# A change to a kernel

A Trainium2 kernel in raw Bass. Each change is traced through the code before it is run; then its result is given, and at the end why.

## The inputs

From the reference program:

~~~python
kernel_name = 'mk_early_fusion_embed_d4_tok_img1024_r4_ca3ba5'
~~~

The reference program's inputs, by name, type and shape:

~~~text
x: float32 [16, 3, 96, 96]
x_txt: int32 [16, 32]
L0_tok_W: float32 [256, 768]
L0_tok_b: float32 [256]
L0_tok_cls_token: float32 [1, 1, 256]
L0_tok_pos_embedding: float32 [1, 37, 256]
L0_txt_emb: float32 [8000, 256]
L0_txt_pos_emb: float32 [1024, 256]
L0_txt_A_diag: float32 [4, 64]
L0_txt_B: float32 [4, 256, 64]
L0_txt_C: float32 [4, 64, 256]
L0_txt_D: float32 [4, 256, 256]
L0_txt_w1: float32 [4, 256, 1024]
L0_txt_b1: float32 [4, 1024]
L0_txt_w2: float32 [4, 1024, 256]
L0_txt_b2: float32 [4, 256]
L0_txt_ln1_s: float32 [4, 256]
L0_txt_ln1_b: float32 [4, 256]
L0_txt_ln2_s: float32 [4, 256]
L0_txt_ln2_b: float32 [4, 256]
L0_txt_lnf_s: float32 [256]
L0_txt_lnf_b: float32 [256]
L0_attn_norm_w: float32 [256]
L0_attn_norm_b: float32 [256]
L0_attn_in_proj_w: float32 [1024, 256]
L0_attn_conv_w: float32 [512, 1, 4]
L0_attn_conv_b: float32 [512]
L0_attn_x_proj_w: float32 [33, 512]
L0_attn_dt_w: float32 [512, 1]
L0_attn_dt_b: float32 [512]
L0_attn_A_log: float32 [512, 16]
L0_attn_D_skip: float32 [512]
L0_attn_out_proj_w: float32 [256, 512]
L0_ffn_router_w0: float32 [256, 32]
L0_ffn_wg0: float32 [32, 256, 128]
L0_ffn_wu0: float32 [32, 256, 128]
L0_ffn_wd0: float32 [32, 128, 256]
L0_ffn_router_w1: float32 [256, 32]
L0_ffn_wg1: float32 [32, 256, 128]
L0_ffn_wu1: float32 [32, 256, 128]
L0_ffn_wd1: float32 [32, 128, 256]
L1_attn_c_attn_w: float32 [256, 768]
L1_attn_c_attn_b: float32 [768]
L1_attn_c_proj_w: float32 [256, 256]
L1_attn_c_proj_b: float32 [256]
L1_ffn_fast_b: float32 [16, 16]
L1_ffn_w_fc: float32 [1024, 256]
L1_ffn_w_proj: float32 [256, 1024]
L1_ffn_u: float32 [1024, 16]
L1_ffn_v: float32 [16, 256]
L1_ffn_gate: float32 []
L2_attn_Wq_w: float32 [256, 256]
L2_attn_Wq_b: float32 [256]
L2_attn_Wk_w: float32 [256, 256]
L2_attn_Wk_b: float32 [256]
L2_attn_Wv_w: float32 [256, 256]
L2_attn_Wv_b: float32 [256]
L2_attn_Wo_w: float32 [256, 256]
L2_attn_Wo_b: float32 [256]
L2_ffn_ln_gamma: float32 [256]
L2_ffn_ln_beta: float32 [256]
L2_ffn_fc1_q: int32 [256, 1024]
L2_ffn_fc1_scales: float32 [2, 1024]
L2_ffn_fc1_bias: float32 [1024]
L2_ffn_fc2_q: int32 [1024, 256]
L2_ffn_fc2_scales: float32 [8, 256]
L2_ffn_fc2_bias: float32 [256]
L3_attn_Wq: float32 [256, 256]
L3_attn_bq: float32 [256]
L3_attn_Wk: float32 [256, 256]
L3_attn_bk: float32 [256]
L3_attn_Wv: float32 [256, 256]
L3_attn_bv: float32 [256]
L3_attn_Wo: float32 [256, 256]
L3_attn_bo: float32 [256]
L3_ffn_router_w: float32 [8, 256]
L3_ffn_w1: float32 [256, 2048]
L3_ffn_w2: float32 [2048, 256]
~~~

## The kernel

This version passes the check below. Parts that the changes do not touch are left out, as marked.

~~~python
from contextlib import ExitStack, contextmanager
import numpy as np
import concourse.bass as bass
from concourse import mybir
ALU = mybir.AluOpType
ACT = mybir.ActivationFunctionType
F32 = mybir.dt.float32
BF16 = mybir.dt.bfloat16
I32 = mybir.dt.int32
AX_X = mybir.AxisListType.X
P = 128
D = 256
# ... lines 13 to 130 left out
def keep_warm(nc, m, bank, products):
    for _ in range(products):
        nc.tensor.matmul(m.bank(bank), m.ident_bf[:, :], m.pick[:, 0:BANK], start=True, stop=True)
def layernorm(nc, m, src, dst, chunks, gamma=None, beta=None, fold=None, work=None, ahead=None, vectors=None,
# ... lines 135 to 145 left out
    with stage(nc, "mean_ready", "centred", "squared", "var_ready", "std_ready", "inv_ready", "scaled", "normed",
# ... lines 147 to 165 left out
        def products(pe):
# ... lines 167 to 191 left out
            keep_warm(nc, m, 7, 5)
# ... lines 193 to 204 left out
        def _(pe):
# ... lines 206 to 227 left out
            for c in range(n_ch):
                keep_warm(nc, m, 7, 2)
                variance(c)
                if c:
                    keep_warm(nc, m, 7, 1)
                    spread_out(c - 1)
            keep_warm(nc, m, 7, 2)
# ... lines 235 to 1004 left out
    before = flat1[:, 3840:3840 + wide_n]
# ... lines 1006 to 1251 left out
def combine(nc, m, blocks):
# ... lines 1253 to 1268 left out
    with stage(nc, "diag_ready", "used", "sum_taken", "step", "inverse_ready", "divided", "summed", "scaled",
               "mid_ready", "mid_taken", "turned", "turned_taken") as (
            block, diag_ready, used, sum_taken, step, inverse_ready, divided, summed, scaled, mid_ready, mid_taken,
# ... lines 1272 to 1294 left out
        def _(dve):
# ... lines 1296 to 1316 left out
                w, tmp, _, _ = layers[i]
                link(nc.vector.tensor_tensor(tmp, tmp, w, ALU.subtract))
                nc.vector.tensor_tensor(tmp, w, tmp, ALU.add).then_inc(summed, 1)
            def gated_rank():
                for c in range(2):
                    dve.wait_ge(mid_ready, c + 1)
                    nc.vector.tensor_scalar(mid[:, c * BANK:(c + 1) * BANK], m.bank(6 + c, BANK, 16),
                                            m.vec[0:16, VEC["gate"][0]:VEC["gate"][0] + 1], None,
                                            ALU.mult).then_inc(mid_taken, 1)
            def take_up(g):
                dve.wait_ge(turned, g + 1)
                k, c = divmod(g, 2)
                nc.vector.tensor_copy(w1[:, k, c * BANK:(c + 1) * BANK], m.bank(2 + g)).then_inc(turned_taken, 1)
            def take_down(g):
                dve.wait_ge(turned, 5 + g)
                nc.vector.tensor_copy(w2[:, 2 * g:2 * g + 2, :].rearrange("p k n -> p (k n)"), m.bank(2 + g))
            def weights_beside(t):
                if t == 0:
                    gated_rank()
                    round_rows(0)
                elif t == 1:
                    add_latent(0)
                elif t == 2:
                    round_rows(1)
                elif t == 3:
                    add_latent(1)
                elif t < 8:
                    take_up(t - 4)
                else:
                    take_down(t - 8)
            dve.wait_ge(m.landed["ternary"], 16 * 5)
            row_scales(0)
            for n in range(4):
                diagonal(n)
            row_scales(1)
            for t in range(NROWT):
                if t + 1 < NROWT:
                    for n in range(4 * t + 4, 4 * t + 8):
                        diagonal(n)
                dve.wait_ge(used, 4 * (t + 1))
                out = m.h[:, :, t * ROWT:(t + 1) * ROWT]
                nc.vector.tensor_tensor(out, out, m.ps[:, (t % 2) * BANK:(t % 2) * BANK + KD * ROWT].rearrange(
                    "p (k n) -> p k n", k=KD), ALU.add).then_inc(sum_taken, 1)
                weights_beside(t)
        @block.tensor
        def _(pe):
            def turn_up(g):
                k, c = divmod(g, 2)
                for i in range(4):
                    j = 4 * c + i
                    to = m.ps[:, (2 + g) * BANK + i * P:(2 + g) * BANK + (i + 1) * P]
                    nc.tensor.matmul(to, tmp_fc[:, j, k * P:(k + 1) * P], m.ident[:, :], start=True, stop=False)
                    ins = nc.tensor.matmul(to, v[:, k * P:(k + 1) * P], mid[:, j * P:(j + 1) * P], start=False,
                                           stop=True)
                ins.then_inc(turned, 1)
            def turn_down(g):
                pe.wait_ge(turned_taken, g + 1)
                for i in range(2):
                    for j in range(2):
                        to = m.ps[:, (2 + g) * BANK + (2 * i + j) * P:(2 + g) * BANK + (2 * i + j + 1) * P]
                        ins = nc.tensor.transpose(to, tmp_proj[:, j, (2 * g + i) * P:(2 * g + i + 1) * P],
                                                  m.ident[:, :])
                ins.then_inc(turned, 1)
            def weights_beside(t):
                if t == 3:
                    pe.wait_ge(mid_taken, 2)
                    pe.wait_ge(scaled, 1)
                if t == 7:
                    pe.wait_ge(scaled, 2)
                if 3 <= t < 7:
                    turn_up(t - 3)
                elif 7 <= t < 11:
                    turn_down(t - 7)
            pe.wait_ge(m.landed["ternary"], 16 * 5)
            for c in range(2):
                nc.tensor.matmul(m.bank(6 + c, BANK, 16), fast_b, u[:, c * BANK:(c + 1) * BANK], start=True,
                                 stop=True).then_inc(mid_ready, 1)
            for t in range(NROWT):
                if t >= 2:
                    pe.wait_ge(sum_taken, t - 1)
# ... lines 1397 to 1402 stand in the diff
                        ins = nc.tensor.matmul(m.ps[:, to:to + ROWT], got[n % ring][:, k * P:(k + 1) * P],
                                               diag[n % 8], start=q == 0 and k == 0, stop=q == 3,
                                               skip_group_check=True)
                    ins.then_inc(used, 1)
                weights_beside(t)
def ternary_weights(m):
    return (m.wb[:, 0:2048].rearrange("p (k n) -> p k n", k=KD), m.wb[:, 2048:4096].rearrange("p (k n) -> p k n", k=8))
def value_room(m):
    return m.big1[:, :, :].rearrange("p a b -> p (a b)")[0:SEQ, 4 * N:4 * N + BATCH * D].rearrange(
        "p (b n) -> p b n", b=BATCH)
def value_rows(nc, m, w_v, v):
    banks = (3, 4, 5, 0)
    def multiply(pe, normed, rows_ready, rows_taken):
        for b in range(BATCH):
            if b >= 4:
                pe.wait_ge(rows_taken, b - 3)
            for k in range(KD):
                ins = nc.tensor.matmul(m.bank(banks[b % 4], D, SEQ), m.xn[:, k, b * SEQ:(b + 1) * SEQ], w_v(k),
                                       start=k == 0, stop=k == KD - 1)
            ins.then_inc(rows_ready, 1)
    def take(act, normed, rows_ready, rows_taken):
        for b in range(BATCH):
            act.wait_ge(rows_ready, b + 1)
            nc.scalar.copy(v[:, b, :], m.bank(banks[b % 4], D, SEQ)).then_inc(rows_taken, 1)
    return ("rows_ready", "rows_taken"), multiply, take, None
def attend(nc, m, mask, v_bias, topk):
    q, k = m.big1[:, 0:2, :], m.big1[:, 2:4, :]
    v = value_room(m)
    flat2 = m.big2[:, :, :].rearrange("p a b -> p (a b)")
    used = [0]
    def room(rows, n, copies):
        start = used[0]
        used[0] += n * copies
        return [flat2[0:rows, start + i * n:start + (i + 1) * n] for i in range(copies)]
    q_out = room(P, QSET, 2)
    PAIR = 2 * HD
    v_out = room(SEQ, HPC * PAIR, 2)
    turned_sb = room(SEQ, HPC * SEQ, 2)
    score = room(P, NQT * SEQ, 4)
    left = room(P, NHARD * SEQ, 2)
    top8 = [a.rearrange("p (j r e) -> p j r e", j=NHARD, r=TOPK // 8) for a in room(P, NHARD * TOPK, 2)]
    head_of = m.head_of[:, :]
    row_max, row_sum = room(P, 8, 4), room(P, 8, 4)
    att = m.s3
    easy = 2 * SEQ
    tile3 = lambda a: a.rearrange("p (j n) -> p j n", n=SEQ)
    wide = lambda a: a.unsqueeze(2).broadcast_to([P, NQT, SEQ])
    steps, ROUND = 2 * BATCH, 4
    def value(i, r, more=0):
        return i * ROUND + (r + more)
    def wait(eng, sem, i, r, more):
        n = value(i, r, more)
        if not (isinstance(n, int) and n <= 0):
            eng.wait_ge(sem, n)
    def batch(i, r):
        return bass.ds((i * 2 + r // 2) * SEQ, SEQ)
    def rounds(eng, step, lead=2):
        for t in range(-lead, ROUND):
            step(t // ROUND, t % ROUND)
        with eng.Fori(1, steps // ROUND - 1) as i:
            for r in range(ROUND):
                step(i, r)
        for t in range(steps - ROUND, steps + 1):
            step(t // ROUND, t % ROUND)
    def has(i, r, more):
        n = value(i, r, more)
        return not isinstance(n, int) or 0 <= n < steps
    def shifted_by(i, r, more):
        return i + (r + more) // ROUND, (r + more) % ROUND
    with stage(nc, "cleared", "q_out_ready", "v_out_ready", "scores_ready", "scores_taken", "shifted", "exp_ready",
               "weights_ready", "turned", "turned_taken", "out_ready", "out_taken", "shift_step",
               "divide_step", "total_ready") as (
            block, cleared, q_out_ready, v_out_ready, scores_ready, scores_taken, shifted, exp_ready, weights_ready,
            turned, turned_taken, out_ready, out_taken, shift_step, divide_step,
            total_ready):
        @block.gpsimd
        def _(pool):
            for c in range(2):
                nc.gpsimd.memset(q_out[c], 0.0)
                nc.gpsimd.memset(v_out[c], 0.0).then_inc(cleared, 1)
# ... lines 1483 to 2047 left out
~~~

## The check

Each version is built for the chip and then run in the instruction-level simulator with its race detector on. The run must end, and the outputs must be finite and agree with the reference within bounds. A version can fail by a data race, a semaphore race, a deadlock, NaN or inf, wrong values, a read of memory that it has not written, or a refusal by the build. The simulator fills memory that was never written with NaN and refuses most reads of bytes that still belong to an earlier tile.

## Change 1, to the kernel above

~~~diff
--- before.py
+++ after.py
@@ -1397,6 +1397,10 @@
                 for q in range(4):
                     n = 4 * t + q
                     pe.wait_ge(m.fetched[n % ring], 16 * (n // ring + 1))
+                    if t == 1 and q == 0:
+                        pe.wait_ge(mid_taken, 2)
+                    if t:
+                        keep_warm(nc, m, 6 + q % 2, 1)
                     pe.wait_ge(diag_ready, n + 1)
                     for k in range(KD):
                         to = (t % 2) * BANK + k * ROWT
~~~

### Trace

1. The diff has one hunk, in the PE body of `combine`, inside `for q in range(4)`. It adds a wait `mid_taken >= 2` at t = 1, q = 0. For every t >= 1 it also adds one `keep_warm(nc, m, 6 + q % 2, 1)` between the `fetched` wait and the `diag_ready` wait. It touches PSUM banks 6 and 7, semaphore `mid_taken`, and reads of `m.ident_bf` and `m.pick[:, 0:BANK]`.

2. What the new instruction writes: `m.bank(bank)` with `start=True, stop=True`, so one full bank. For q = 0, 1, 2, 3 the banks are 6, 7, 6, 7. The stationary operand is `m.ident_bf[:, :]`, 128 columns by its name and use, so all four quadrants of the bank are written. Nothing crosses a bank boundary.

3. Who else uses banks 6 and 7 in this stage? PE first writes `m.bank(6 + c, BANK, 16)` for c = 0, 1 and increments `mid_ready` to 1 and 2. DVE reads those in `gated_rank`, incrementing `mid_taken` on each read. Does a new product overwrite bank 6 before it is read? At t = 0 `if t:` is false. At t = 1, q = 0 the wait for 2 stands before the product. Both increments are attached to the reading instructions, so both reads have completed. The same queue carries every later product, so the single wait covers all of them.

4. Could the new wait be met by something else, or never? The printed increments of `mid_taken` are the two in `gated_rank`, called once at t == 0. Their total is 2. The old wait at t == 3 asks for the same 2 and still passes. It does not depend on a fresh increment.

5. Cycle check by hand. PE at t = 0 needs `fetched` and `diag_ready` 1 to 4, and raises `used` to 4. DVE has made diagonals 0 to 3 before its loop. In its t = 0 trip it makes 4 to 7, waits `used >= 4`, adds bank 0 into `m.h`, increments `sum_taken`, then calls `gated_rank`. That waits on `mid_ready` 1 and 2, issued by PE before its loop. None of these printed waits needs PE to have entered t = 1. The diagonal ring is `diag[n % 8]`, so 4 to 7 use fresh slots. PE then passes the new wait. The bodies of `diagonal` and `row_scales` are left out.

6. Middle and last trips. At t = 5 the accumulation goes to bank 1, `turn_up(2)` goes to bank 4, and DVE `take_up` reads bank 3 or an earlier one. At t = 10 the sums go to bank 0 and `turn_down(3)` goes to bank 5. `turn_up` and `turn_down` use 2 + g with g at most 3, so banks 2 to 5. At the last t the new products still go to 6 and 7, where no printed access by DVE remains after `gated_rank`.

7. Does `start=True` in the middle of the q loop spoil the open sum? The sum starts only at q == 0 and k == 0, and q = 1 to 3 add onto bits set in bank 0 or 1. The Trainium skill's PSUM page says that a first-matmul flag clears bits only in the 2 KiB bank holding its output. A product in bank 6 or 7 leaves bits in 0 and 1 set. Before q = 0 the product precedes the sum's own start. The numbers in `m.h` stay the same.

8. Same-engine neighbours. The new product follows the `mid` matmuls in banks 6 and 7, with PE writes landing in issue order per the same page. `ins.then_inc(used, 1)` stays attached to the last diagonal matmul, since `ins` is reassigned in the k loop and `keep_warm` returns nothing into it. So `used` rises exactly once per n, as before.

9. Operands. Both are SBUF matrices in the identical call that `layernorm` makes with bank 7, so the output of BANK fp32 columns fits one bank. The name `ident_bf` points to bf16; whether `m.pick` is still intact when `combine` runs depends on lines left out. The printed part of `combine` writes `mid`, `w1`, `w2`, `tmp`, `m.h` and diagonals, none of them under that name.

10. After the stage, banks 6 and 7 hold junk. A later user would have to start its own group; the printed users of `m.bank` write before reading. The stage's closing order is in unseen lines, but PE already ends with matmuls there.

11. Weighing: no fault is found in bank use, counts or group flags. The riskiest access is the first write of bank 6 at t = 1 against DVE's `gated_rank` read, closed by `pe.wait_ge(mid_taken, 2)` placed before it. The remaining doubt is the unseen lifetime of `m.pick`. The forecast is a pass.

Verdict before the run: it passes the check (chance of passing: 88 in 100).

### Result

The version passed the check. It also gave the right result on a Trainium2 chip.

## Why change 1 passed

A near version deadlocked:

~~~text
DeadlockException: Deadlock detected!
simulate(): machine quiescent with 30 timeline(s) still parked — deadlock:
  core 0 I-4864: parked on SemWait { wait: SyncWait { sync_type: semaphore, id: 135, ant_name: Some("used"), wait_mode: sem_ge_imm, wait_value: Some(1), wait_reg: None }, receive_overhead_ns: 8 }
  core 0 I-5005: parked on SemWait { wait: SyncWait { sync_type: semaphore, id: 140, ant_name: Some("summed"), wait_mode: sem_ge_imm, wait_value: Some(1), wait_reg: None }, receive_overhead_ns: 8 }
[cut]
~~~

From that version to this one:

~~~diff
--- before.py
+++ after.py
@@ -1398,7 +1398,8 @@
                     n = 4 * t + q
                     pe.wait_ge(m.fetched[n % ring], 16 * (n // ring + 1))
-                    if t == 0:
+                    if t == 1 and q == 0:
                         pe.wait_ge(mid_taken, 2)
-                    keep_warm(nc, m, 6 + q % 2, 1)
+                    if t:
+                        keep_warm(nc, m, 6 + q % 2, 1)
                     pe.wait_ge(diag_ready, n + 1)
                     for k in range(KD):
~~~

The easiest break is the place of the added wait. `mid_taken` reaches 2 only in DVE's `gated_rank`, which `weights_beside(0)` calls after `dve.wait_ge(used, 4 * (t + 1))`, that is `used` >= 4. PE must therefore finish all four products groups of t = 0 before it may ask for `mid_taken` >= 2.

`if t == 1 and q == 0:` does that, and `if t:` keeps the warming products out of banks 6 and 7 until then. The one wait then orders both DVE reads before every later warming product, since these all sit behind it on PE.

The near version put the wait under `if t == 0:`. PE stopped at n = 0 with `used` at 0, and DVE needed 4 before it could raise `mid_taken`. The message agrees: a waiter for `used` >= 1 is parked, so not even the first increment came. The waiter for `summed` >= 1 is likely downstream, because `add_latent` comes in a later DVE trip. The engines of the parked ids are not printed.

The deciding rule comes from the code: a wait must not stand before the increments that its own supplier needs. The open sums in banks 0 and 1 stay intact because, by the skill's PSUM page, a first-matmul flag clears bits only in its own bank.

The trace in hindsight. Step 5 decided it: it traced `used` to 4, then `gated_rank`, then `mid_taken` to 2, and found that none of this needs PE in t = 1. Step 3 closed the overwrite of banks 6 and 7, and step 7 the bank-wide clearing of bits. Step 9 left the lifetime of `m.pick` to unseen lines, step 5 the bodies of `diagonal` and `row_scales`, and step 10 the closing of the stage; the passing run in the simulator, and the right result on the chip, settle these for the tested inputs.

To carry over. When a wait is added in front of filler matmuls that reuse PSUM banks, trace what the engine raising that semaphore must itself receive first, and place the wait after the instructions that supply it but before the first overwrite.
